# PE interaction and MLP loop of the DLRM tower: ordering of the pair transposes after the last look-up, and the pass loop

A Trainium2 kernel in raw Bass, reviewed for correctness before it was run.

## The reference

~~~python
import numpy as np
import jax
import jax.numpy as jnp
def _softmax(x, axis=-1):
    return jax.nn.softmax(x, axis=axis)
def _gelu(x):
    return jax.nn.gelu(x, approximate=True)
def _silu(x):
    return jax.nn.silu(x)
def _sigmoid(x):
    return jax.nn.sigmoid(x)
def _layernorm(x, axis=-1, eps=1e-05):
    m = jnp.mean(x, axis=axis, keepdims=True)
    v = jnp.var(x, axis=axis, keepdims=True)
    return (x - m) / jnp.sqrt(v + eps)
def _scatter_add(tgt, idx, src, axis=0):
    return tgt.at[idx].add(src)
def _segment_sum(src, seg, n):
    return jax.ops.segment_sum(src, seg, n)
kernel_name = 'mk_dlrm_tower_d1_rec_r8_9914cb'
def setup_inputs(seed: int=0):
    np.random.seed(seed)
    _w = jnp.asarray
    def _rec_inputs():
        import jax
        import jax.numpy as jnp
        _tk = jax.random.key(seed)
        ids = jnp.stack([jax.random.randint(jax.random.fold_in(_tk, 200 + f), (512,), 0, v, jnp.int32) for f, v in enumerate([1250, 12500, 1250, 1000, 1250, 1250, 125000, 12500, 1250, 1000, 1000, 1250, 1000, 12500, 12500, 12500, 12500, 1250, 12500, 12500, 1250, 1250, 1000, 1250, 1250, 1000])], axis=1)
        tbl_0 = 0.05 * jax.random.normal(jax.random.fold_in(_tk, 500 + 0), (1250, 128), jnp.float32)
        tbl_1 = 0.05 * jax.random.normal(jax.random.fold_in(_tk, 500 + 1), (12500, 128), jnp.float32)
        tbl_2 = 0.05 * jax.random.normal(jax.random.fold_in(_tk, 500 + 2), (1250, 128), jnp.float32)
        tbl_3 = 0.05 * jax.random.normal(jax.random.fold_in(_tk, 500 + 3), (1000, 128), jnp.float32)
        tbl_4 = 0.05 * jax.random.normal(jax.random.fold_in(_tk, 500 + 4), (1250, 128), jnp.float32)
        tbl_5 = 0.05 * jax.random.normal(jax.random.fold_in(_tk, 500 + 5), (1250, 128), jnp.float32)
        tbl_6 = 0.05 * jax.random.normal(jax.random.fold_in(_tk, 500 + 6), (125000, 128), jnp.float32)
        tbl_7 = 0.05 * jax.random.normal(jax.random.fold_in(_tk, 500 + 7), (12500, 128), jnp.float32)
        tbl_8 = 0.05 * jax.random.normal(jax.random.fold_in(_tk, 500 + 8), (1250, 128), jnp.float32)
        tbl_9 = 0.05 * jax.random.normal(jax.random.fold_in(_tk, 500 + 9), (1000, 128), jnp.float32)
        tbl_10 = 0.05 * jax.random.normal(jax.random.fold_in(_tk, 500 + 10), (1000, 128), jnp.float32)
        tbl_11 = 0.05 * jax.random.normal(jax.random.fold_in(_tk, 500 + 11), (1250, 128), jnp.float32)
        tbl_12 = 0.05 * jax.random.normal(jax.random.fold_in(_tk, 500 + 12), (1000, 128), jnp.float32)
        tbl_13 = 0.05 * jax.random.normal(jax.random.fold_in(_tk, 500 + 13), (12500, 128), jnp.float32)
        tbl_14 = 0.05 * jax.random.normal(jax.random.fold_in(_tk, 500 + 14), (12500, 128), jnp.float32)
        tbl_15 = 0.05 * jax.random.normal(jax.random.fold_in(_tk, 500 + 15), (12500, 128), jnp.float32)
        tbl_16 = 0.05 * jax.random.normal(jax.random.fold_in(_tk, 500 + 16), (12500, 128), jnp.float32)
        tbl_17 = 0.05 * jax.random.normal(jax.random.fold_in(_tk, 500 + 17), (1250, 128), jnp.float32)
        tbl_18 = 0.05 * jax.random.normal(jax.random.fold_in(_tk, 500 + 18), (12500, 128), jnp.float32)
        tbl_19 = 0.05 * jax.random.normal(jax.random.fold_in(_tk, 500 + 19), (12500, 128), jnp.float32)
        tbl_20 = 0.05 * jax.random.normal(jax.random.fold_in(_tk, 500 + 20), (1250, 128), jnp.float32)
        tbl_21 = 0.05 * jax.random.normal(jax.random.fold_in(_tk, 500 + 21), (1250, 128), jnp.float32)
        tbl_22 = 0.05 * jax.random.normal(jax.random.fold_in(_tk, 500 + 22), (1000, 128), jnp.float32)
        tbl_23 = 0.05 * jax.random.normal(jax.random.fold_in(_tk, 500 + 23), (1250, 128), jnp.float32)
        tbl_24 = 0.05 * jax.random.normal(jax.random.fold_in(_tk, 500 + 24), (1250, 128), jnp.float32)
        tbl_25 = 0.05 * jax.random.normal(jax.random.fold_in(_tk, 500 + 25), (1000, 128), jnp.float32)
        _rk = jax.random.fold_in(_tk, 7)
        r_dense_x = -0.000514642 + 1.00011 * jax.random.normal(jax.random.fold_in(_rk, 101), (512, 128), jnp.float32)
        W_top1 = 0.0456912 * jax.random.normal(jax.random.fold_in(_tk, 801), (479, 512), jnp.float32)
        W_top2 = 0.0441942 * jax.random.normal(jax.random.fold_in(_tk, 802), (512, 256), jnp.float32)
        W_top3 = 0.0625 * jax.random.normal(jax.random.fold_in(_tk, 803), (256, 1), jnp.float32)
        b_top1 = jnp.zeros((512,), jnp.float32)
        b_top2 = jnp.zeros((256,), jnp.float32)
        return (r_dense_x, ids, tbl_0, tbl_1, tbl_2, tbl_3, tbl_4, tbl_5, tbl_6, tbl_7, tbl_8, tbl_9, tbl_10, tbl_11, tbl_12, tbl_13, tbl_14, tbl_15, tbl_16, tbl_17, tbl_18, tbl_19, tbl_20, tbl_21, tbl_22, tbl_23, tbl_24, tbl_25, W_top1, b_top1, W_top2, b_top2, W_top3)
    r_dense_x, ids, tbl_0, tbl_1, tbl_2, tbl_3, tbl_4, tbl_5, tbl_6, tbl_7, tbl_8, tbl_9, tbl_10, tbl_11, tbl_12, tbl_13, tbl_14, tbl_15, tbl_16, tbl_17, tbl_18, tbl_19, tbl_20, tbl_21, tbl_22, tbl_23, tbl_24, tbl_25, W_top1, b_top1, W_top2, b_top2, W_top3 = _rec_inputs()
    def _L0_rec_setup():
        import jax, jax.numpy as jnp
        import numpy as np
        F = 26
        D = 128
        B = 2048
        _TRIU_I, _TRIU_J = np.triu_indices(F + 1, k=1)
        _TRIU_I = jnp.asarray(_TRIU_I)
        _TRIU_J = jnp.asarray(_TRIU_J)
        key = jax.random.key(seed)
        k1, k2 = jax.random.split(key)
        sparse_x = jax.random.normal(k1, (B, F, D), dtype=jnp.float32)
        dense_x = jax.random.normal(k2, (B, D), dtype=jnp.float32)
        return {'sparse_x': sparse_x, 'dense_x': dense_x}
    _L0_rec_all = _L0_rec_setup()
    _L0_rec_in = {k: v for k, v in _L0_rec_all.items() if k in ()}
    del _L0_rec_all
    return {'r_dense_x': r_dense_x, 'ids': ids, 'tbl_0': tbl_0, 'tbl_1': tbl_1, 'tbl_2': tbl_2, 'tbl_3': tbl_3, 'tbl_4': tbl_4, 'tbl_5': tbl_5, 'tbl_6': tbl_6, 'tbl_7': tbl_7, 'tbl_8': tbl_8, 'tbl_9': tbl_9, 'tbl_10': tbl_10, 'tbl_11': tbl_11, 'tbl_12': tbl_12, 'tbl_13': tbl_13, 'tbl_14': tbl_14, 'tbl_15': tbl_15, 'tbl_16': tbl_16, 'tbl_17': tbl_17, 'tbl_18': tbl_18, 'tbl_19': tbl_19, 'tbl_20': tbl_20, 'tbl_21': tbl_21, 'tbl_22': tbl_22, 'tbl_23': tbl_23, 'tbl_24': tbl_24, 'tbl_25': tbl_25, 'W_top1': W_top1, 'b_top1': b_top1, 'W_top2': W_top2, 'b_top2': b_top2, 'W_top3': W_top3}
def reference(r_dense_x, ids, tbl_0, tbl_1, tbl_2, tbl_3, tbl_4, tbl_5, tbl_6, tbl_7, tbl_8, tbl_9, tbl_10, tbl_11, tbl_12, tbl_13, tbl_14, tbl_15, tbl_16, tbl_17, tbl_18, tbl_19, tbl_20, tbl_21, tbl_22, tbl_23, tbl_24, tbl_25, W_top1, b_top1, W_top2, b_top2, W_top3):
    import jax
    import jax.numpy as jnp
    def _L0_rec_ref(sparse_x, dense_x):
        import jax, jax.numpy as jnp
        import numpy as np
        F = 26
        D = 128
        B = 2048
        _TRIU_I, _TRIU_J = np.triu_indices(F + 1, k=1)
        _TRIU_I = jnp.asarray(_TRIU_I)
        _TRIU_J = jnp.asarray(_TRIU_J)
        combined = jnp.concatenate([sparse_x, dense_x[:, None, :]], axis=1)
        interact = jnp.einsum('bfd,bgd->bfg', combined, combined)
        return interact[:, _TRIU_I, _TRIU_J]
    e = jnp.stack([tbl_0[ids[:, 0]], tbl_1[ids[:, 1]], tbl_2[ids[:, 2]], tbl_3[ids[:, 3]], tbl_4[ids[:, 4]], tbl_5[ids[:, 5]], tbl_6[ids[:, 6]], tbl_7[ids[:, 7]], tbl_8[ids[:, 8]], tbl_9[ids[:, 9]], tbl_10[ids[:, 10]], tbl_11[ids[:, 11]], tbl_12[ids[:, 12]], tbl_13[ids[:, 13]], tbl_14[ids[:, 14]], tbl_15[ids[:, 15]], tbl_16[ids[:, 16]], tbl_17[ids[:, 17]], tbl_18[ids[:, 18]], tbl_19[ids[:, 19]], tbl_20[ids[:, 20]], tbl_21[ids[:, 21]], tbl_22[ids[:, 22]], tbl_23[ids[:, 23]], tbl_24[ids[:, 24]], tbl_25[ids[:, 25]]], axis=1)
    z = _L0_rec_ref(e, r_dense_x)
    z = z.reshape(z.shape[0], -1)
    h = jnp.concatenate([z, r_dense_x], axis=1)
    h = jnp.maximum(h @ W_top1 + b_top1, 0.0)
    h = jnp.maximum(h @ W_top2 + b_top2, 0.0)
    y = h @ W_top3
    return y
_drawn_inputs = setup_inputs
def setup_inputs(seed=0):
    import zlib
    import numpy as np
    out = dict(_drawn_inputs(seed))
    spreads = {'b_top1': (0.0, 0.1), 'b_top2': (0.0, 0.1)}
    factors = {}
    for name, (base, spread) in spreads.items():
        noise = np.random.default_rng([zlib.crc32(name.encode()), seed]).standard_normal(out[name].shape)
        drawn = base * np.exp(spread * noise) if base else spread * noise
        out[name] = jnp.asarray(drawn.astype(out[name].dtype))
    for name, factor in factors.items():
        out[name] = (out[name] * factor).astype(out[name].dtype)
    return out
~~~

## The kernel before

This version failed with a data race:

~~~text
PsumBankConflict: PSUM bank conflict (core 0): PE WRITE(look_ps) and the earlier Activation READ(look_ps) both use PSUM bank 4, partitions 0-31, and nothing orders them: the earlier instruction is Activation instruction #37 and engine PE is only synchronized with Activation instructions through #36. Two engines may not access one 2048-byte PSUM bank within the same 32-partition quadrant at the same time, reads included and whether or not their bytes overlap (here partitions 0-127 on Activation and 0-127 on PE): the bank is one single-ported RAM per partition and the hardware does not arbitrate. On trn2 the NEFF runs to completion and NRT reports TRAINIUM_NC_ERROR_TYPE_PSUM_COLLISION (NRT_EXEC_COMPLETED_WITH_ERR, code 1004), a colliding read can return corrupted data and a colliding Activation or DVE write is mostly dropped; measured for every pairing of a PE write, an Activation read or write and a DVE read or write in one block, clean across quadrants and across banks. Order the two with a semaphore wait, or put them on different banks. (neuron-cc's scheduler fences such pairs, in a pass concourse does not run; Tile serializes the accesses to each PSUM bank.)
Prior Instruction I-1275 : ACT TensorCopy out=[dt.float32@known_set+16:[[2816, 128], [22, 128], [1, 2]]] in=[dt.float32@look_ps_set+256:[[2048, 128], [1, 256]]]  update:S[known_saved]++1
[cut]
~~~

~~~python
from contextlib import ExitStack
import concourse.bass as bass
from concourse import mybir
F32 = mybir.dt.float32
F32R = mybir.dt.float32r
I32 = mybir.dt.int32
ALU = mybir.AluOpType
ACT = mybir.ActivationFunctionType
P = 128
TILES = 4
BATCH = TILES * P
FIELDS = 26
SLOTS = FIELDS + 1
D = 128
VOCAB = [1250, 12500, 1250, 1000, 1250, 1250, 125000, 12500, 1250, 1000, 1000, 1250, 1000,
         12500, 12500, 12500, 12500, 1250, 12500, 12500, 1250, 1250, 1000, 1250, 1250, 1000]
LOOK_FIELDS = [3, 9, 10, 12, 22, 25, 0, 2, 4, 5]
GATHER_FIELDS = [f for f in range(FIELDS) if f not in LOOK_FIELDS]
NL = len(LOOK_FIELDS)
NG = len(GATHER_FIELDS)
DENSE = NL
SLOT_FIELDS = LOOK_FIELDS + [FIELDS] + GATHER_FIELDS
CHUNKS = [-(-VOCAB[f] // P) for f in LOOK_FIELDS]
MAX_CHUNKS = max(CHUNKS)
CHUNK_KINDS = sorted(set(CHUNKS))
COUPLES = NL // 2
STEPS = [CHUNKS[2 * j] for j in range(COUPLES)]
STEP0 = [sum(STEPS[:j]) for j in range(COUPLES + 1)]
ACT_STEPS = [0, 1, 1, 1, 1]
DVE_STEPS = [STEPS[j] - ACT_STEPS[j] for j in range(COUPLES)]
DVE_STEP0 = [sum(DVE_STEPS[:j]) for j in range(COUPLES + 1)]
ACT_STEP0 = [sum(ACT_STEPS[:j]) for j in range(COUPLES + 1)]
RING = 8
WIDE_HELD = 2
HEAD = 4
assert all(CHUNKS[2 * j] == CHUNKS[2 * j + 1] for j in range(COUPLES))
assert STEPS[0] <= RING
ARENA = 68
PLACE = [0, 8, 16, 24, 32, 40, 48, 58, 0, 10]
FREED_BY = [None] * 8 + [0, 1]
for _i in range(8, NL):
    _last = max(f for f in range(8) if PLACE[f] < PLACE[_i] + CHUNKS[_i] and PLACE[_i] < PLACE[f] + CHUNKS[f])
    assert FREED_BY[_i] == _last // 2
HELD = 2
PASSES = TILES // HELD
GROUP = 4
NGROUPS = NG // GROUP
H1 = 512
H2 = 256
N1 = H1 // P
N2 = H2 // P
HALF = N1 // 2
JQ = P // 4
QB = JQ // 2
PACKS = [
    (16, 0, [(1, 0, 11), (0, 1, 16)]),
    (8, 0, [(1, 0, 8), (0, 1, 8)]),
    (4, 0, [(8, 8, 3), (1, 0, 4), (0, 1, 4)]),
    (24, 16, [(1, 0, 3), (0, 1, 8)]),
    (2, 0, [(4, 4, 6), (1, 0, 2), (0, 1, 2)]),
    (1, 0, [(2, 2, 13)]),
    (26, 24, [(0, 1, 2)]),
]
PACK_ENDS = [0, 2, 6]
DOTS = [(16, 11, 1), (4, 12, 3), (1, 3, len(PACKS))]
def pack_order():
    order = []
    for g0, f0, dims in PACKS:
        box = [(f0, g0)]
        for step_g, step_f, count in dims:
            box = [(f + n * step_f, g + n * step_g) for f, g in box for n in range(count)]
        order += box
    return order
PAIRS = SLOTS * (SLOTS - 1) // 2
assert sorted(pack_order()) == [(f, g) for f in range(SLOTS) for g in range(f + 1, SLOTS)]
PAIR_CHUNKS = -(-PAIRS // P)
def pack_count(dims):
    n = 1
    for _, _, count in dims:
        n *= count
    return n
for _c, _end in enumerate(PACK_ENDS):
    assert sum(pack_count(dims) for _, _, dims in PACKS[:_end + 1]) >= min(PAIRS, (_c + 1) * P)
def turn_index(t, g):
    return 1 + t * NGROUPS + g
def build(nc, ids_gather, ids_look, x, tables, looks, w1, b1, w2, b2, w3, out):
    with ExitStack() as ctx:
        def sb(name, shape, dt=F32):
            return ctx.enter_context(nc.sbuf_tensor(name, shape, dt))
        def sem(name):
            return ctx.enter_context(nc.semaphore(name))
        ident = sb("ident", [P, P])
        zeros = sb("zeros", [P, P])
        row_ids = sb("row_ids", [P, len(CHUNK_KINDS), MAX_CHUNKS])
        minus_ids = sb("minus_ids", [P, len(CHUNK_KINDS), MAX_CHUNKS])
        ids_rows = sb("ids_rows", [P, TILES * NG], I32)
        ids_wide = sb("ids_wide", [P, WIDE_HELD, 2 * BATCH], I32)
        with nc.sbuf_tensor("table", [P, ARENA, D], F32) as table:
            pass
        low = sb("low", [P, ARENA, D], F32R)
        high = sb("high", [P, ARENA, D], F32R)
        onehot = sb("onehot", [P, RING, 2 * BATCH], F32R)
        apart = sb("apart", [P, 2 * BATCH])
        rows = sb("rows", [P, HELD * NG, D])
        x_rows = sb("x_rows", [P, TILES, D])
        dense = sb("dense", [P, BATCH])
        vecs = sb("vecs", [P, HELD * P // 2, SLOTS, 2])
        known = sb("known", [P, (BATCH - HELD * P) // 2, NL + 1, 2])
        dots = sb("dots", [P, SLOTS, 32])
        pairs = sb("pairs", [P, PAIR_CHUNKS * P])
        pairs_t = sb("pairs_t", [P, PAIR_CHUNKS, P])
        w1_sb = sb("w1_sb", [P, PAIR_CHUNKS + 1, H1])
        w2_sb = sb("w2_sb", [P, N1, H2])
        w3_sb = sb("w3_sb", [P, N2])
        b1_sb = sb("b1_sb", [P, N1])
        b2_sb = sb("b2_sb", [P, N2])
        h1 = sb("h1", [P, N1, P])
        h2 = sb("h2", [P, N2, P])
        y = sb("y", [1, BATCH])
        turn_ps = ctx.enter_context(nc.psum_tensor("turn_ps", [P, 2, 512], F32))
        gram_ps = ctx.enter_context(nc.psum_tensor("gram_ps", [P, 2, 512], F32))
        look_ps = ctx.enter_context(nc.psum_tensor("look_ps", [P, 4, 512], F32))
        ids_landed = sem("ids_landed")
        wide_landed = [sem(f"wide_landed{j}") for j in range(COUPLES)]
        wide_first_landed = sem("wide_first_landed")
        table_first_landed = sem("table_first_landed")
        table_landed = [sem(f"table_landed{i}") for i in range(NL)]
        x_landed, w1_landed, w2_landed, small_landed = sem("x_landed"), sem("w1_landed"), sem("w2_landed"), sem("small_landed")
        rows_landed = [[sem(f"rows_landed{h}_{g}") for g in range(NGROUPS)] for h in range(HELD)]
        blank = sem("blank")
        consts_ready = sem("consts_ready")
        zeros_ready = sem("zeros_ready")
        high_ready = sem("high_ready")
        low_ready = sem("low_ready")
        hot_dve = sem("hot_dve")
        hot_act = sem("hot_act")
        hot_first = sem("hot_first")
        high_first = sem("high_first")
        low_first = sem("low_first")
        apart_ready = sem("apart_ready")
        minus_ready = sem("minus_ready")
        step_used = sem("step_used")
        look_saved = sem("look_saved")
        known_saved = sem("known_saved")
        last_look_saved = sem("last_look_saved")
        turned = sem("turned")
        turn_saved = sem("turn_saved")
        gram_done = sem("gram_done")
        dots_ready = sem("dots_ready")
        pairs_packed = sem("pairs_packed")
        pairs_turned = sem("pairs_turned")
        pairs_saved = [sem("pairs_saved_act"), sem("pairs_saved_dve")]
        h1_done = sem("h1_done")
        h1_saved = [sem("h1_saved_dve"), sem("h1_saved_act")]
        h2_done = sem("h2_done")
        h2_saved = [sem("h2_saved_dve"), sem("h2_saved_act")]
        y_done = sem("y_done")
        y_saved = sem("y_saved")
        out_landed = sem("out_landed")
        def part(arena, i):
            return arena[:, PLACE[i]:PLACE[i] + CHUNKS[i], :]
        def kind(j):
            return CHUNK_KINDS.index(STEPS[j])
        def h1_cols(n):
            return look_ps[:, 2 + n // HALF, (n % HALF) * P:(n % HALF + 1) * P]
        def turned_pairs(c):
            return look_ps[:, 1 - c % 2, (2 + c // 2) * P:(3 + c // 2) * P]
        def tile_vecs(t, slots):
            h = t % HELD
            return vecs[:, h * P // 2:(h + 1) * P // 2, slots, :]
        def head_part(arena):
            return arena[:, PLACE[0]:PLACE[0] + HEAD, :]
        def rest_part(arena):
            return arena[:, PLACE[0] + HEAD:PLACE[0] + CHUNKS[0], :]
        block = ctx.enter_context(nc.Block())
        @block.sync
        def _(sp):
            def wide_dma(j):
                if j >= WIDE_HELD:
                    sp.wait_ge(hot_dve, DVE_STEP0[j - WIDE_HELD + 1])
                    if ACT_STEP0[j - WIDE_HELD + 1] > 0:
                        sp.wait_ge(hot_act, ACT_STEP0[j - WIDE_HELD + 1])
                sp.dma_start(ids_wide[:, j % WIDE_HELD, :],
                             ids_look[j * 2 * BATCH:(j + 1) * 2 * BATCH].rearrange("(o n) -> o n", o=1)
                             .to_broadcast([P, 2 * BATCH])).then_inc(wide_landed[j], 16)
            def table_dma(i):
                if FREED_BY[i] is not None:
                    sp.wait_ge(step_used, STEP0[FREED_BY[i] + 1])
                sp.dma_start(part(table, i), looks[i].rearrange("(p k) d -> p k d", p=P)
                             ).then_inc(table_landed[i], 16)
            sp.dma_start(ids_rows[:], ids_gather).then_inc(ids_landed, 16)
            first_table = looks[0].rearrange("(p k) d -> p k d", p=P)
            first_ids = ids_look[0:2 * BATCH].rearrange("(f n) -> f n", f=2)
            sp.dma_start(ids_wide[:, 0, 0:BATCH], first_ids[0:1].to_broadcast([P, BATCH])
                         ).then_inc(wide_first_landed, 16)
            sp.dma_start(head_part(table), first_table[:, 0:HEAD]).then_inc(table_first_landed, 16)
            sp.dma_start(rest_part(table), first_table[:, HEAD:]).then_inc(table_landed[0], 16)
            sp.dma_start(ids_wide[:, 0, BATCH:], first_ids[1:2].to_broadcast([P, BATCH])
                         ).then_inc(wide_landed[0], 16)
            table_dma(1)
            wide_dma(1)
            table_dma(2)
            table_dma(3)
            sp.dma_start(x_rows[:], x.rearrange("(t p) d -> p t d", p=P)).then_inc(x_landed, 16)
            table_dma(4)
            table_dma(5)
            table_dma(6)
            wide_dma(2)
            table_dma(7)
            table_dma(8)
            wide_dma(3)
            table_dma(9)
            wide_dma(4)
            sp.dma_start(w1_sb[:].rearrange("p c n -> p (c n)"), w1).then_inc(w1_landed, 16)
            sp.dma_start(b1_sb[:], b1).then_inc(small_landed, 16)
            sp.dma_start(b2_sb[:], b2).then_inc(small_landed, 16)
            sp.dma_start(w3_sb[:], w3).then_inc(small_landed, 16)
            sp.dma_start(w2_sb[:], w2.rearrange("(n p) m -> p n m", p=P)).then_inc(w2_landed, 16)
            sp.wait_ge(y_saved, TILES + 1)
            sp.dma_start(out.rearrange("b o -> o b"), y[:]).then_inc(out_landed, 16)
            sp.wait_ge(out_landed, 16)
        @block.gpsimd
        def _(pool):
            for n, chunks in enumerate(CHUNK_KINDS):
                nc.gpsimd.iota(row_ids[:, n, 0:chunks], pattern=[[1, chunks]], base=0, channel_multiplier=chunks,
                               allow_small_or_imprecise_dtypes=True).then_inc(consts_ready, 1)
            nc.gpsimd.memset(ident[:], 0.0).then_inc(blank, 1)
            pool.wait_ge(blank, 1)
            nc.gpsimd.affine_select(out=ident[:], in_=ident[:], compare_op=ALU.not_equal, fill=1.0, base=0,
                                    pattern=[[-1, P]], channel_multiplier=1).then_inc(consts_ready, 1)
            pool.wait_ge(ids_landed, 16)
            for t in range(TILES):
                h = t % HELD
                for i in range(NG):
                    if t >= HELD and i % GROUP == 0:
                        pool.wait_ge(turned, turn_index(t - HELD, i // GROUP) + 1)
                    nc.gpsimd.indirect_dma_start(
                        rows[:, h * NG + i, :], None, tables[GATHER_FIELDS[i]],
                        bass.IndirectOffsetOnAxis(ap=ids_rows[:, t * NG + i:t * NG + i + 1], axis=0)
                    ).then_inc(rows_landed[h][i // GROUP], 16)
        @block.tensor
        def _(pe):
            def first_look_up(f):
                head = HEAD if f == 0 else 1
                order = [(name, k) for name in ("high", "low") for k in range(head)]
                order += [(name, k) for k in range(head, STEPS[0]) for name in ("high", "low")]
                for name, k in order:
                    if name == "high":
                        pe.wait_ge(hot_first if f == 0 else hot_dve, k + 1)
                    if f == 0 and k == 0:
                        pe.wait_ge(high_first if name == "high" else low_first, 1)
                    if k == head or f == 1 and k == 0:
                        pe.wait_ge(high_ready if name == "high" else low_ready, f + 1)
                    weights = part(high if name == "high" else low, f)[:, k, :]
                    mm = nc.tensor.matmul(look_ps[:, f, :], weights, onehot[:, k, f * BATCH:(f + 1) * BATCH],
                                          start=(name == "high" and k == 0),
                                          stop=(name == "low" and k == STEPS[0] - 1))
                    if f == 1 and name == "low":
                        mm.then_inc(step_used, 1)
            def look_up(j):
                if j >= 2:
                    pe.wait_ge(look_saved, j - 1)
                for k in range(STEPS[j]):
                    if k < DVE_STEPS[j]:
                        pe.wait_ge(hot_dve, DVE_STEP0[j] + k + 1)
                    else:
                        pe.wait_ge(hot_act, ACT_STEP0[j] + k - DVE_STEPS[j] + 1)
                    for f in range(2):
                        for name in ("high", "low"):
                            i = 2 * j + f
                            if k == 0:
                                pe.wait_ge(high_ready if name == "high" else low_ready, i + 1)
                            weights = part(high if name == "high" else low, i)[:, k, :]
                            mm = nc.tensor.matmul(look_ps[:, j % 2 * 2 + f, :], weights,
                                                  onehot[:, (STEP0[j] + k) % RING, f * BATCH:(f + 1) * BATCH],
                                                  start=(name == "high" and k == 0),
                                                  stop=(name == "low" and k == STEPS[j] - 1))
                    mm.then_inc(step_used, 1)
                    if j == COUPLES - 1 and k % 2 == 1 and k < 2 * NGROUPS:
                        pe.wait_ge(turn_saved, turn_index(0, k // 2) - 1)
                        pe.wait_ge(rows_landed[0][k // 2], 16 * GROUP)
                        turn(turn_index(0, k // 2), 0, k // 2)
            def turn_x():
                pe.wait_ge(x_landed, 16)
                for i in range(TILES):
                    mm = nc.tensor.transpose(turn_ps[:, 0, i * P:(i + 1) * P], x_rows[:, i, :], ident[:])
                mm.then_inc(turned, 1)
            def turn(n, h, g):
                for i in range(GROUP):
                    mm = nc.tensor.transpose(turn_ps[:, n % 2, i * P:(i + 1) * P],
                                             rows[:, h * NG + g * GROUP + i, :], ident[:])
                mm.then_inc(turned, 1)
            def turn_second(r, g):
                pe.wait_ge(turn_saved, r * (HELD * NGROUPS) + turn_index(1, g) - 1)
                pe.wait_ge(rows_landed[1][g], r * (16 * GROUP) + 16 * GROUP)
                turn(turn_index(1, g), 1, g)
            def turn_next(g):
                pe.wait_ge(turn_saved, turn_index(2, g) - 1)
                pe.wait_ge(rows_landed[0][g], PASSES * (16 * GROUP))
                turn(turn_index(2, g), 0, g)
            def gram(h):
                for b in range(2):
                    for q in range(QB):
                        for j in range(4):
                            s = h * P + j * JQ + b * QB + q
                            v = vecs[:, s // 2, :, s % 2]
                            mm = nc.tensor.matmul(gram_ps[32 * j:32 * j + SLOTS, b, q * SLOTS:(q + 1) * SLOTS],
                                                  v, v, start=True, stop=True)
                mm.then_inc(gram_done, 1)
            def layer1_dense(r, h):
                for n in range(N1):
                    nc.tensor.matmul(h1_cols(n), w1_sb[:, PAIR_CHUNKS, n * P:(n + 1) * P],
                                     dense[:, bass.ds(r * (HELD * P) + h * P, P)],
                                     start=(n % HALF == 0), stop=False, skip_group_check=True)
            def turn_pairs(r, h, c):
                pe.wait_ge(pairs_packed, r * (HELD * PAIR_CHUNKS) + h * PAIR_CHUNKS + c + 1)
                if c == 1:
                    pe.wait_ge(y_saved, r * HELD + h + 1)
                if c == 2:
                    pe.wait_ge(pairs_saved[0], r * (HELD * 2) + h * 2 + 1)
                nc.tensor.transpose(turned_pairs(c), pairs[:, c * P:(c + 1) * P], ident[:]).then_inc(pairs_turned, 1)
            def layer1_pairs(r, h, c):
                if c < 2:
                    pe.wait_ge(pairs_saved[0], r * (HELD * 2) + h * 2 + c + 1)
                else:
                    pe.wait_ge(pairs_saved[1], r * HELD + h + 1)
                for n in range(N1):
                    mm = nc.tensor.matmul(h1_cols(n), w1_sb[:, c, n * P:(n + 1) * P],
                                          pairs_t[:, c, :], start=False, stop=(c == PAIR_CHUNKS - 1),
                                          skip_group_check=True)
                    if c == PAIR_CHUNKS - 1 and n % HALF == HALF - 1:
                        mm.then_inc(h1_done, 1)
            def layer1(r, h):
                turn_pairs(r, h, 0)
                turn_pairs(r, h, 1)
                layer1_pairs(r, h, 0)
                turn_pairs(r, h, 2)
                layer1_pairs(r, h, 1)
                layer1_pairs(r, h, 2)
            def layer2(r, h, m):
                for n in range(N1):
                    if m == 0:
                        pe.wait_ge(h1_saved[n // HALF], r * (HELD * HALF) + h * HALF + n % HALF + 1)
                    mm = nc.tensor.matmul(look_ps[:, m, 0:P], w2_sb[:, n, m * P:(m + 1) * P],
                                          h1[:, n, :], start=(n == 0), stop=(n == N1 - 1))
                mm.then_inc(h2_done, 1)
            def layer3(r, h):
                for m in range(N2):
                    pe.wait_ge(h2_saved[m], r * HELD + h + 1)
                    mm = nc.tensor.matmul(look_ps[0:1, 0, P:2 * P], w3_sb[:, m:m + 1], h2[:, m, :],
                                          start=(m == 0), stop=(m == N2 - 1))
                mm.then_inc(y_done, 1)
            pe.wait_ge(zeros_ready, 1)
            for b in range(2):
                for q in range(0, QB, 4):
                    nc.tensor.matmul(gram_ps[:, b, q * SLOTS:(q + 4) * SLOTS], zeros[:], zeros[:, 0:4 * SLOTS],
                                     start=True, stop=True)
            first_look_up(0)
            first_look_up(1)
            pe.wait_ge(consts_ready, len(CHUNK_KINDS) + 1)
            turn_x()
            for j in range(1, COUPLES):
                look_up(j)
            pe.wait_ge(last_look_saved, 1)
            pe.wait_ge(w1_landed, 16)
            pe.wait_ge(w2_landed, 16)
            with pe.Fori(0, PASSES - 1) as r:
                pe.wait_ge(look_saved, r + COUPLES)
                pe.wait_ge(turn_saved, r * (HELD * NGROUPS) + turn_index(1, 0))
                gram(0)
                layer1_dense(r, 0)
                layer1(r, 0)
                turn_second(r, 0)
                layer2(r, 0, 0)
                turn_second(r, 1)
                layer2(r, 0, 1)
                turn_second(r, 2)
                turn_second(r, 3)
                layer3(r, 0)
                pe.wait_ge(look_saved, r * 2 + COUPLES)
                pe.wait_ge(turn_saved, r * (HELD * NGROUPS) + turn_index(2, 0))
                gram(1)
                layer1_dense(r, 1)
                layer1(r, 1)
                layer2(r, 1, 0)
                layer2(r, 1, 1)
                layer3(r, 1)
                for g in range(NGROUPS):
                    turn_next(g)
        @block.vector
        def _(dve):
            copy = nc.vector.tensor_copy
            def subtract(out, a, b):
                return nc.vector.tensor_tensor(out, a, b.bitcast(F32), ALU.subtract)
            def make_low(i):
                dve.wait_ge(high_ready, i + 1)
                subtract(part(low, i), part(table, i), part(high, i)).then_inc(low_ready, 1)
            def make_first_hot(f, k0, k1):
                for k in range(k0, k1):
                    cols = slice(f * BATCH, (f + 1) * BATCH)
                    nc.vector.tensor_scalar(onehot[:, k, cols], ids_wide[:, 0, cols], row_ids[:, kind(0), k:k + 1],
                                            None, ALU.is_equal).then_inc(hot_first if f == 0 else hot_dve, 1)
            def make_hot(j, k):
                if k == 0:
                    dve.wait_ge(wide_landed[j], 16)
                q = STEP0[j] + k
                dve.wait_ge(step_used, q - RING + 1)
                nc.vector.tensor_scalar(onehot[:, q % RING, :], ids_wide[:, j % WIDE_HELD, :],
                                        row_ids[:, kind(j), k:k + 1], None, ALU.is_equal).then_inc(hot_dve, 1)
            def pack(t):
                dve.wait_ge(gram_done, t + 1)
                done = at = 0
                for piece, (first, count, until) in enumerate(DOTS):
                    products = gram_ps[:, :, 0:QB * SLOTS].rearrange("p h (q g) -> p g h q", g=SLOTS)
                    nc.vector.transpose(dots[:, first:first + count, :], products[:, first:first + count]
                                        ).then_inc(dots_ready, 1)
                    dve.wait_ge(dots_ready, t * len(DOTS) + piece + 1)
                    for m in range(done, until):
                        g, f, dims = PACKS[m]
                        n = pack_count(dims)
                        src = bass.AP(tensor=dots[:].tensor, offset=g * 32 + f,
                                      ap=[[SLOTS * 32, P]] + [[32 * step_g + step_f, count]
                                                              for step_g, step_f, count in dims])
                        names = "abc"[:len(dims)]
                        dst = pairs[:, at:at + n]
                        if len(dims) > 1:
                            dst = dst.rearrange(f"p ({' '.join(names)}) -> p {' '.join(names)}",
                                                **{a: d[2] for a, d in zip(names, dims)})
                        ins = copy(dst, src)
                        if m in PACK_ENDS:
                            ins.then_inc(pairs_packed, 1)
                        at += n
                    done = until
            def save_pairs(t):
                dve.wait_ge(pairs_turned, (t + 1) * PAIR_CHUNKS)
                copy(pairs_t[:, 2, :], turned_pairs(2)).then_inc(pairs_saved[1], 1)
            def save_h1(t):
                dve.wait_ge(h1_done, t * 2 + 1)
                for n in range(HALF):
                    nc.vector.tensor_scalar(h1[:, n, :], h1_cols(n), b1_sb[:, n:n + 1],
                                            0.0, ALU.add, ALU.max).then_inc(h1_saved[0], 1)
            def save_h2(t):
                dve.wait_ge(h2_done, t * 2 + 1)
                nc.vector.tensor_scalar(h2[:, 0, :], look_ps[:, 0, 0:P], b2_sb[:, 0:1], 0.0, ALU.add,
                                        ALU.max).then_inc(h2_saved[0], 1)
            nc.vector.memset(zeros[:], 0.0).then_inc(zeros_ready, 1)
            nc.vector.memset(pairs[:, PAIRS:], 0.0)
            dve.wait_ge(consts_ready, len(CHUNK_KINDS))
            for n, chunks in enumerate(CHUNK_KINDS):
                nc.vector.tensor_scalar(minus_ids[:, n, 0:chunks], row_ids[:, n, 0:chunks], -1.0, None, ALU.mult
                                        ).then_inc(minus_ready, 1)
            dve.wait_ge(wide_first_landed, 16)
            make_first_hot(0, 0, HEAD)
            dve.wait_ge(high_first, 1)
            subtract(head_part(low), head_part(table), head_part(high)).then_inc(low_first, 1)
            make_first_hot(0, HEAD, STEPS[0])
            dve.wait_ge(high_ready, 1)
            subtract(rest_part(low), rest_part(table), rest_part(high)).then_inc(low_ready, 1)
            dve.wait_ge(wide_landed[0], 16)
            make_first_hot(1, 0, HEAD)
            make_low(1)
            make_first_hot(1, HEAD, STEPS[0])
            for j in range(1, COUPLES):
                make_low(2 * j)
                make_hot(j, 0)
                make_low(2 * j + 1)
                for k in range(1, DVE_STEPS[j]):
                    make_hot(j, k)
            dve.wait_ge(step_used, STEP0[COUPLES])
            results = look_ps[:, (COUPLES - 1) % 2 * 2 + 1, :].rearrange("p (b o) -> p b o", o=2)
            copy(vecs[:, :, NL - 1, :], results[:, 0:HELD * P // 2]).then_inc(last_look_saved, 1)
            copy(known[:, :, NL - 1, :], results[:, HELD * P // 2:]).then_inc(last_look_saved, 1)
            dve.wait_ge(small_landed, 48)
            for t in range(TILES):
                pack(t)
                save_pairs(t)
                save_h1(t)
                save_h2(t)
        @block.scalar
        def _(act):
            copy = nc.scalar.copy
            def make_high(i):
                act.wait_ge(table_landed[i], 16)
                copy(part(high, i), part(table, i)).then_inc(high_ready, 1)
            def make_hot(j):
                k = DVE_STEPS[j]
                q = STEP0[j] + k
                m = ACT_STEP0[j]
                act.wait_ge(wide_landed[j], 16)
                act.wait_ge(step_used, q - RING + 1)
                if m > 0:
                    act.wait_ge(hot_act, m)
                nc.scalar.activation(apart[:], ids_wide[:, j % WIDE_HELD, :], ACT.Abs,
                                     bias=minus_ids[:, kind(j), k:k + 1]).then_inc(apart_ready, 1)
                act.wait_ge(apart_ready, m + 1)
                nc.scalar.activation(onehot[:, q % RING, :], apart[:], ACT.Relu, bias=1.0, scale=-1.0
                                     ).then_inc(hot_act, 1)
            def save_look(j):
                act.wait_ge(step_used, STEP0[j + 1])
                fields = 2 if j < COUPLES - 1 else 1
                b = j % 2 * 2
                results = look_ps[:, b:b + fields, :].rearrange("p f (b o) -> p b f o", o=2)
                slots = slice(2 * j, 2 * j + fields)
                mine = copy(vecs[:, :, slots, :], results[:, 0:HELD * P // 2])
                if j == COUPLES - 1:
                    mine.then_inc(look_saved, 1)
                later = copy(known[:, :, slots, :], results[:, HELD * P // 2:])
                if j < COUPLES - 1:
                    later.then_inc(look_saved, 1)
                else:
                    later.then_inc(known_saved, 1)
            def save_x():
                act.wait_ge(turned, 1)
                copy(dense[:], turn_ps[:, 0, :])
                turned_x = turn_ps[:, 0, :].rearrange("p (b o) -> p b o", o=2)
                copy(vecs[:, :, DENSE, :], turned_x[:, 0:HELD * P // 2])
                copy(known[:, :, DENSE, :], turned_x[:, HELD * P // 2:]).then_inc(turn_saved, 1)
            def place_known(t):
                act.wait_ge(gram_done, t - HELD + 1)
                act.wait_ge(known_saved, 1)
                act.wait_ge(last_look_saved, 2)
                at = (t - HELD) * P // 2
                copy(tile_vecs(t, slice(0, NL + 1)), known[:, at:at + P // 2]).then_inc(look_saved, 1)
            def save_turn(t, g):
                n = turn_index(t, g)
                s = NL + 1 + g * GROUP
                act.wait_ge(turned, n + 1)
                copy(tile_vecs(t, slice(s, s + GROUP)),
                     turn_ps[:, n % 2, :].rearrange("p (s b o) -> p b s o", s=GROUP, o=2)).then_inc(turn_saved, 1)
            def save_pairs(t):
                for c in range(2):
                    act.wait_ge(pairs_turned, t * PAIR_CHUNKS + c + 1)
                    copy(pairs_t[:, c, :], turned_pairs(c)).then_inc(pairs_saved[0], 1)
            def save_h1(t):
                act.wait_ge(h1_done, t * 2 + 2)
                for n in range(HALF, N1):
                    nc.scalar.activation(h1[:, n, :], h1_cols(n), ACT.Relu,
                                         bias=b1_sb[:, n:n + 1]).then_inc(h1_saved[1], 1)
            def save_h2(t):
                act.wait_ge(h2_done, t * 2 + 2)
                nc.scalar.activation(h2[:, 1, :], look_ps[:, 1, 0:P], ACT.Relu,
                                     bias=b2_sb[:, 1:2]).then_inc(h2_saved[1], 1)
            def save_y(t):
                act.wait_ge(y_done, t + 1)
                copy(y[:, t * P:(t + 1) * P], look_ps[0:1, 0, P:2 * P]).then_inc(y_saved, 1)
            act.wait_ge(zeros_ready, 1)
            nc.scalar.activation(y[:, 0:P], zeros[0:1, :], ACT.Relu).then_inc(y_saved, 1)
            act.wait_ge(minus_ready, len(CHUNK_KINDS))
            act.wait_ge(table_first_landed, 16)
            copy(head_part(high), head_part(table)).then_inc(high_first, 1)
            act.wait_ge(table_landed[0], 16)
            copy(rest_part(high), rest_part(table)).then_inc(high_ready, 1)
            make_high(1)
            make_high(2)
            make_high(3)
            save_look(0)
            make_hot(1)
            make_high(4)
            make_high(5)
            save_x()
            save_look(1)
            make_hot(2)
            make_high(6)
            make_high(7)
            save_look(2)
            make_hot(3)
            make_high(8)
            make_high(9)
            save_look(3)
            make_hot(4)
            save_turn(0, 0)
            save_turn(0, 1)
            save_turn(0, 2)
            save_turn(0, 3)
            save_look(4)
            act.wait_ge(small_landed, 48)
            save_pairs(0)
            save_h1(0)
            save_turn(1, 0)
            save_turn(1, 1)
            save_h2(0)
            save_turn(1, 2)
            save_turn(1, 3)
            save_y(0)
            place_known(2)
            save_pairs(1)
            save_h1(1)
            save_h2(1)
            save_y(1)
            for g in range(NGROUPS):
                save_turn(2, g)
            place_known(3)
            save_pairs(2)
            save_h1(2)
            save_turn(3, 0)
            save_turn(3, 1)
            save_h2(2)
            save_turn(3, 2)
            save_turn(3, 3)
            save_y(2)
            save_pairs(3)
            save_h1(3)
            save_h2(3)
            save_y(3)
def kernel(**inputs):
    import numpy as np
    import concourse.bacc as bacc
    from concourse.bass_utils import run_bass_kernel_spmd
    row_of = {}
    for i in range(SLOTS):
        for j in range(i + 1, SLOTS):
            row_of[i, j] = len(row_of)
    order = [row_of[tuple(sorted((SLOT_FIELDS[f], SLOT_FIELDS[g])))] for f, g in pack_order()]
    w1_in = np.asarray(inputs["W_top1"])
    w1 = np.zeros(((PAIR_CHUNKS + 1) * P, H1), w1_in.dtype)
    w1[:PAIRS] = w1_in[np.array(order)]
    w1[PAIR_CHUNKS * P:] = w1_in[PAIRS:]
    ids = np.asarray(inputs["ids"])
    arrays = {
        "ids_gather": ids[:, GATHER_FIELDS].reshape(TILES, P, NG).transpose(1, 0, 2).reshape(P, -1),
        "ids_look": ids[:, LOOK_FIELDS].T.reshape(-1),
        "x": inputs["r_dense_x"],
        "w1": w1.reshape(PAIR_CHUNKS + 1, P, H1).transpose(1, 0, 2).reshape(P, -1),
        "b1": np.asarray(inputs["b_top1"]).reshape(N1, P).T,
        "w2": inputs["W_top2"],
        "b2": np.asarray(inputs["b_top2"]).reshape(N2, P).T,
        "w3": np.asarray(inputs["W_top3"]).reshape(N2, P).T,
    }
    for i, f in enumerate(LOOK_FIELDS):
        rows = np.asarray(inputs[f"tbl_{f}"])
        padded = np.zeros((CHUNKS[i] * P, D), rows.dtype)
        padded[:VOCAB[f]] = rows
        arrays[f"tbl_{f}"] = padded
    for f in GATHER_FIELDS:
        arrays[f"tbl_{f}"] = inputs[f"tbl_{f}"]
    nc = bacc.Bacc("TRN2", target_bir_lowering=False, num_devices=1)
    given, dram = {}, {}
    for name, a in arrays.items():
        given[f"{name}_dram"] = np.ascontiguousarray(a)
        dram[name] = nc.dram_tensor(f"{name}_dram", given[f"{name}_dram"].shape,
                                    mybir.dt.from_np(given[f"{name}_dram"].dtype), kind="ExternalInput").ap()
    out = nc.dram_tensor("out_dram", (BATCH, 1), F32, kind="ExternalOutput").ap()
    build(nc, dram["ids_gather"], dram["ids_look"], dram["x"], {f: dram[f"tbl_{f}"] for f in GATHER_FIELDS},
          [dram[f"tbl_{f}"] for f in LOOK_FIELDS], dram["w1"], dram["b1"], dram["w2"], dram["b2"], dram["w3"], out)
    result = run_bass_kernel_spmd(nc, [given], core_ids=[0])
    return result.results[0]["out_dram"]
~~~

## The change

The tensor engine runs gram, pair transposes and three MLP layers for two held tiles per pass, inside a hardware loop over the passes. The pair transposes reuse the PSUM banks that held the last look-up couple. The first transpose now waits for the Vector copies out of its bank, and the second waits for the Scalar copy into `known`. The loop is written to cover all `PASSES` passes, so that tiles 0 to 3 are all computed.

~~~diff
--- before.py
+++ after.py
@@ -313,9 +313,12 @@
                                      dense[:, bass.ds(r * (HELD * P) + h * P, P)],
                                      start=(n % HALF == 0), stop=False, skip_group_check=True)
             def turn_pairs(r, h, c):
                 pe.wait_ge(pairs_packed, r * (HELD * PAIR_CHUNKS) + h * PAIR_CHUNKS + c + 1)
+                if c == 0:
+                    pe.wait_ge(last_look_saved, 2)
                 if c == 1:
+                    pe.wait_ge(known_saved, 1)
                     pe.wait_ge(y_saved, r * HELD + h + 1)
                 if c == 2:
                     pe.wait_ge(pairs_saved[0], r * (HELD * 2) + h * 2 + 1)
                 nc.tensor.transpose(turned_pairs(c), pairs[:, c * P:(c + 1) * P], ident[:]).then_inc(pairs_turned, 1)
@@ -363,9 +366,9 @@
                 look_up(j)
             pe.wait_ge(last_look_saved, 1)
             pe.wait_ge(w1_landed, 16)
             pe.wait_ge(w2_landed, 16)
-            with pe.Fori(0, PASSES - 1) as r:
+            with pe.Fori(0, PASSES) as r:
                 pe.wait_ge(look_saved, r + COUPLES)
                 pe.wait_ge(turn_saved, r * (HELD * NGROUPS) + turn_index(1, 0))
                 gram(0)
                 layer1_dense(r, 0)
~~~

## The check

The check is the build for the chip, then a run in the instruction-level simulator with its race detector on. The run must end, and the outputs must be finite and agree with the reference within bounds. The ways it can end:

A. it passes
B. a data race: two accesses to the same memory (SBUF, PSUM or DRAM) that nothing orders, a PSUM bank conflict among them
C. a semaphore race: a wait that different increments can meet, or an increment or clear that is not ordered with a wait and can change what the wait sees
D. deadlock or hang: instructions wait on each other for ever, whether the build finds the cycle, the simulator stops, or the run times out
E. NaN or inf turns up in an output or on the way
F. wrong values: finite, but they differ from the reference by more than the check allows
G. a read of memory that was never written or still holds another tile's data, or an access out of bounds
H. the build refuses the kernel: no space, an operand or instruction that the hardware rules do not allow, or a check of the builder such as low-precision accumulation
I. the chip stops the program with an error

## The review, before the run

**The reported conflict.** The last couple, j=4, uses `look_ps` banks 0 and 1. ACT reads bank 0 in `save_look(4)`, and DVE reads bank 1 in its two `results` copies. `turned_pairs(c)` writes bank `1 - c % 2`, so c=1 hits bank 0.
- `pe.wait_ge(known_saved, 1)` is raised by ACT's last read of bank 0, which closes the reported pair.
- `pe.wait_ge(last_look_saved, 2)` covers both DVE reads of bank 1 before c=0.
- Both counts are reached once and never fall, so repeating the waits each trip is harmless. Neither copy depends on the transposes, so no cycle appears.

**Other bank reuse.** The PSUM page of the Trainium skill asks for ordering per bank and quadrant, reads included.
- c=2 writes bank 1 after `pairs_saved[0]` reaches 2t+1, so ACT has read chunk 0.
- `layer2` m=0 writes bank 0 after `layer1_pairs` c=1 waited for 2t+2. m=1 writes bank 1 after `pairs_saved[1]`.
- `layer3` overwrites bank 0 after `h2_saved[0]`. The next tile's c=1 waits for `y_saved` ≥ t+1, counting the seed increment on `y`.
- `h1_cols` uses banks 2 and 3. Tile 0 is ordered by `look_saved` ≥ 5, later tiles by the `h1_saved` waits.
- `gram_ps` is rewritten only after the previous tile's `pairs_packed` waits. Rows 27–31 of each quadrant were initialised by the zero matmuls.

**Accumulation flags.** `start=(n % HALF == 0)` clears a whole bank, and the second column block then overwrites. No other group is open in banks 2 and 3.

**Counts over trips r=0 and r=1.**
- `look_saved` ends at 5+2=7. The waits are 5, 5, 6, 7.
- `turn_saved` ends at 17. The gram waits are 5, 9, 13, 17.
- `turn_second` waits for 4+g, then 12+g. Its bank parity agrees with ACT's, because 5+g and 13+g have equal parity.
- `rows_landed[1]` is waited at 64, then 128. `turn_next` waits for 128 on `rows_landed[0]`.
- In trip 1 `turn_next` repeats tile 2. ACT has finished with `turn_ps` by then (`turn_saved` 17), no more gathers arrive, and the extra `turned` counts meet no wait.
- `h1_saved`, `h2_saved`, `pairs_saved` and `y_saved` match t=0..3. The output DMA waits for `y_saved` 5.

**Engine order.** ACT serves `save_h1`, two turns, `save_h2`, two turns and `save_y`, the order in which PE produces them. `place_known(2)` and `place_known(3)` wait for `gram_done` 1 and 2, both raised earlier. No cycle was found.

**SBUF reuse.** `pairs`, `pairs_t`, `h1` and `h2` are rewritten only after PE semaphores that follow their last reads. `known` is read after `known_saved` and `last_look_saved` 2. The padding of `pairs` is zeroed. `dense` at r=1, h=1 ends at column 512, exactly its size.

**Numerics.** The high/low split, fp32 gram and fp32 layers are unchanged.

**Least trusted place: `with pe.Fori(0, PASSES) as r`.** The body is valid for exactly r=0 and r=1.
- If the end is exclusive, this gives two trips. The former bound gave one trip, leaving `y_saved` at 3 against a wait of 5.
- If the end is inclusive, the former bound was right and a third trip starts. Its `look_saved` wait of 7 passes, but its `turn_saved` wait is 16+5=21 against a final 17, so PE would hang.

The earlier failure does not settle this, because the conflict fell in trip 0 either way. The old spelling hints at an inclusive end. Changing it alongside the race repair hints that the end was found to be exclusive, which is also the usual convention. The second reading is somewhat likelier.

Chances: A 0.58, B 0.05, C 0.01, D 0.31, E 0.005, F 0.02, G 0.01, H 0.01, I 0.005.

Forecast: A

## The result

The version passed the check.

## Why

The pass rests on two places: the order of PE and the two copying engines on `look_ps` banks 0 and 1, and the number of trips of the PE loop.

**Bank 0.** The last couple, j=4, leaves its results in banks 0 and 1. ACT makes two reads of bank 0 in `save_look(4)`: one into `vecs`, which raises `look_saved`, and a later one into `known`, which raises `known_saved`. In the earlier version PE waited for `look_saved` and not for `known_saved`. The tool's report agrees: PE "is only synchronized with Activation instructions through #36", and the unordered read is #37, the copy into `known_set` with `update:S[known_saved]++1`.

By code order, PE's next write to bank 0 is the transpose for c=1, since `turned_pairs(c)` picks bank `1 - c % 2`. Its old wait, `pe.wait_ge(y_saved, r * HELD + h + 1)`, needs 1 at tile 0. ACT's seed activation on `y` supplies that 1 long before `save_look(4)`, so it ordered nothing there. `pe.wait_ge(known_saved, 1)` now does.

**Bank 1.** `pe.wait_ge(last_look_saved, 2)` covers both DVE reads before c=0. This wait may be redundant. The `pairs_packed` increments come from DVE instructions that follow both copies in the same queue, and the old report, as far as it is printed, names bank 0 only (PSUM bank 4, the first bank of `look_ps`). A version with just one of the two new waits was not run.

**Trip count.** The body fits r=0 and r=1 and no other count. A third trip would pass its `look_saved` wait (2+5=7) and then wait for `turn_saved` at 2*8+5=21. ACT raises that semaphore 17 times, once in `save_x` and 16 times in `save_turn`, so PE would wait for ever. A single trip would leave `y_saved` at 1+2=3, while the output DMA waits for `TILES + 1`, which is 5. The run ended with right values, so `Fori(0, PASSES)` made two trips and its end is exclusive.

It follows that the old bound, `PASSES - 1`, gave one trip and would have hung had the bank conflict not come first. That hang was not run.

**The second trip.** `gram` waits for `turn_saved` at 13 and 17 and `look_saved` at 6 and 7, which are exactly the totals after tiles 2 and 3 are placed. `turn_next` runs again and re-transposes the rows of tile 2. This is harmless: PE has already waited for 17, so ACT's last read of `turn_ps` is done, and no gather is left to write `rows`. PE raises `turned` to 21 in all, while the largest wait on it is 17.

**Later reuse of the banks.** The c=2 transpose waits for `pairs_saved[0]` at 2t+1, layer 2 follows the waits on both `pairs_saved` semaphores, and layer 3 waits for both `h2_saved`. From tile 1 on, the `y_saved` wait is a real one, because it asks for t+1 counts.

The evidence does not separate the three edits, and it does not show how close the values came to the bounds.

## On a chip

The simulator's race detector accepted the order of accesses, and the PSUM page of the Trainium skill says the chip itself neither arbitrates nor stalls on a bank conflict, so the chip depends on those same waits. Nothing shown tells how the F32R look-up matmuls round on silicon, and no chip run is shown.

## The review in hindsight

The forecast was right. The deciding step was to take the loop's semaphore counts through r=0 and r=1: "The body is valid for exactly r=0 and r=1." This reduced the new loop bound to one question, whether the loop's end is exclusive, with a definite outcome for each answer: 5 against 3 on `y_saved` for the old bound, or 21 against 17 on `turn_saved` for a third trip. The pass settles it as exclusive.

The review also traced the reported conflict to its cause and checked that neither new wait could close a cycle.

Two small points could be sharper. It rightly said that the `last_look_saved` wait covers bank 1, without noting that the `pairs_packed` increments already come after both DVE copies in DVE's queue. It also listed the `y_saved` wait among the safe ones without saying why it failed to protect tile 0 before: the seed increment satisfies it at once.

The 0.31 left on a hang came from the spelling of the old bound, which is weak evidence about the loop itself, since the version with that bound had not passed.

## What to carry to other kernels

When a PSUM bank passes from one phase to the next, list every read of its old contents and wait for the last one on each engine that reads it; a semaphore raised after the first of two reads leaves the second open. A wait met by a seed increment orders nothing that comes after the seed on the first trip, so check the first use apart from the steady state. When a loop bound changes, work out the final total of each semaphore and compare it with the waits for one trip fewer and one trip more.
